# A change to a kernel

A Trainium2 kernel in raw Bass. Each change is traced through the code before it is run; then its result is given, and at the end why.

## The inputs

From the reference program:

~~~python
kernel_name = 'mk_adaln_d2_jaxref_r8_ba14d4'
~~~

The reference program's inputs, by name, type and shape:

~~~text
L0_attn_x: float32 [32, 256, 128]
L0_attn_Wq: float32 [128, 128]
L0_attn_Wk: float32 [128, 128]
L0_attn_Wv: float32 [128, 128]
L0_attn_Wo: float32 [128, 128]
L0_attn_ln_g: float32 [128]
L0_attn_ln_b: float32 [128]
L0_attn_head_scales: float32 [8]
L0_attn_head_dirs: float32 [8, 3]
L0_ffn_gate_w: bfloat16 [32, 128]
L0_ffn_bias: float32 [32]
L0_ffn_W1: bfloat16 [32, 128, 64]
L0_ffn_W3: bfloat16 [32, 128, 64]
L0_ffn_W2: bfloat16 [32, 64, 128]
L0_ffn_sw1: bfloat16 [64, 128]
L0_ffn_sw3: bfloat16 [64, 128]
L0_ffn_sw2: bfloat16 [128, 64]
L0_c: float32 [32, 128]
L0_wmod: float32 [128, 768]
L1_attn_Wk: float32 [128, 128]
L1_attn_bk: float32 [128]
L1_attn_Wq: float32 [128, 128]
L1_attn_bq: float32 [128]
L1_attn_Wv: float32 [128, 128]
L1_attn_bv: float32 [128]
L1_attn_Wbeta: float32 [16, 128]
L1_attn_bbeta: float32 [16]
L1_attn_conv_k: float32 [128, 4]
L1_attn_conv_q: float32 [128, 4]
L1_attn_conv_v: float32 [128, 4]
L1_attn_rms_w: float32 [8]
L1_attn_Wout: float32 [128, 128]
L1_attn_bout: float32 [128]
L1_ffn_norm_scale: float32 [128]
L1_ffn_w_router: float32 [8, 128]
L1_ffn_w_up: float32 [8, 704, 128]
L1_ffn_w_down: float32 [8, 128, 352]
L1_c: float32 [32, 128]
L1_wmod: float32 [128, 768]
~~~

## The kernel

This version passes the check below. Parts that the changes do not touch are left out, as marked.

~~~python
from contextlib import ExitStack
import numpy as np
import concourse.bass as bass
from concourse import mybir
F32 = mybir.dt.float32
BF16 = mybir.dt.bfloat16
U32 = mybir.dt.uint32
ALU = mybir.AluOpType
ACT = mybir.ActivationFunctionType
AX = mybir.AxisListType
B, T, D = 32, 256, 128
N = B * T
LN_EPS = 1e-5
RMS_EPS = 1e-6
CH = 512
# ... lines 16 to 26 left out
E1, HID, K1 = 8, 352, 2
# ... lines 28 to 160 left out
RC = CH // SLOT
class Rstd:
    STEPS = 7
# ... lines 164 to 182 left out
def load_phase(nc, dram, g):
    SIDE = PAR * TILES
    LAST = NCH // PAR - 1
    ROOT = Rstd.STEPS
    with Scope(nc, "load") as s:
        rows = s.sb("rows", [128, 4, PAR, TILES, D])
        unit = s.sb("unit", [128, PAR, TILES, D])
# ... lines 190 to 197 left out
        shift = s.sb("shift", [128, 2, 2 * SIDE])
# ... lines 199 to 202 left out
        c = s.sems("ln_in stats moments v guess newton shift")
        k = [s.sems("rows_in0 rows_in1 rows_in2 rows_in3 unit by_channel modulated by_token unit2 by_channel2 xn x_turned passed", par) for par in range(PAR)]
# ... lines 205 to 207 left out
        both = range(PAR)
# ... lines 209 to 212 left out
        def _(sp):
            for i in range(0, LAST + 1):
                for par in both:
                    if i > 3:
                        sp.wait_ge(k[par].unit, i - 3)
# ... lines 218 to 223 left out
        def _(pe):
# ... lines 225 to 232 left out
            def channels(i):
                for par in both:
                    pe.wait_ge(k[par].unit, i + 1)
# ... lines 236 to 269 left out
        def _(act):
            def modulate(i):
                for par in both:
# ... lines 273 to 276 left out
                    for j in range(BPC):
                        b = batch(i, par, j)
                        last = nc.scalar.activation(h[:, i % 3, par, j * T:(j + 1) * T], channel[par][:, j * T:(j + 1) * T],
                                                    ACT.Identity, scale=g.mod[:, 0, 1, bass.ds(b, 1)],
                                                    bias=g.mod[:, 0, 0, bass.ds(b, 1)])
                    last.then_inc(k[par].modulated, 1)
            def norm2(i):
                run = i + 1
                act.wait_ge(c.shift, run + 1)
                for par in both:
# ... lines 287 to 289 left out
                    for r in range(TILES):
                        j = SIDE + par * TILES + r
                        last = nc.scalar.activation(unit2[:, par, r, :], token[par][:, 128 * r:128 * r + 128], ACT.Identity,
                                                    scale=y[:, run % 2, j:j + 1], bias=shift[:, run % 2, j:j + 1])
                    last.then_inc(k[par].unit2, 1)
            def affine(i):
                for par in both:
                    act.wait_ge(k[par].by_channel2, i + 1)
                    nc.scalar.activation(g.xnT[:, cols(i, par)], channel2[par][:, :], ACT.Identity,
                                         scale=ln[:, 0:1], bias=ln[:, 1:2]).then_inc(k[par].xn, 1)
# ... lines 300 to 308 left out
        def _(dve):
# ... lines 310 to 321 left out
            def roots(run, first, done):
                some = slice(first, 2 * SIDE)
                dve.wait_ge(c.stats, done)
                if run > 0:
                    dve.wait_ge(c.shift, run)
                for j in range(first, 2 * SIDE):
                    last = nc.vector.bn_aggr(moments[:, j, :], stats[:, j, :])
                last.then_inc(c.moments, 1)
                dve.wait_ge(c.moments, run + 1)
                nc.vector.tensor_scalar(v[:, some], moments[:, some, 1], LN_EPS, None, ALU.add).then_inc(c.v, 1)
                dve.wait_ge(c.v, run + 1)
                if run > 1:
                    for par in both:
                        dve.wait_ge(k[par].unit, min(run + 1, LAST + 1))
                        dve.wait_ge(k[par].unit2, run - 1)
                root = y[:, run % 2, some]
                nc.vector.tensor_scalar(root.bitcast(mybir.dt.int32), v[:, some].bitcast(mybir.dt.int32),
                                        -0.5, Rstd.MAGIC, ALU.mult, ALU.add).then_inc(c.guess, 1)
                dve.wait_ge(c.guess, run + 1)
                refine_roots(nc, dve, root, t[:, some], v[:, some], c.newton, ROOT * run)
                dve.wait_ge(c.newton, ROOT * (run + 1))
                nc.vector.scalar_tensor_tensor(shift[:, run % 2, some], moments[:, some, 0], -1.0, root, ALU.mult, ALU.mult)\
                    .then_inc(c.shift, 1)
# ... lines 345 to 365 left out
        def _(pool):
            def norm(i, run, first):
                pool.wait_ge(c.shift, run + 1)
                for par in both:
# ... lines 370 to 376 left out
                    last.then_inc(k[par].unit, 1)
# ... lines 378 to 386 left out
def attention_phase(nc, dram, g):
    with Scope(nc, "attn") as s:
# ... lines 389 to 421 left out
        k = s.sems("w_in cleared ones share_ready q_made k_made v_made rows_made kp_made tq tk q_ready k_ready v_turned"
                   " rows_copied less_qp kp_copied ran_max ran_min ga_made gb_made less_max geo_cols geo_own"
                   " recip coef weighted combined summed out_made x_done")
        by_bank = [s.sems("scored max_read att_exp", n) for n in range(BANKS)]
# ... lines 426 to 429 left out
        def _(sp):
            sp.dma_start(w[:, :, :], dram["w_attn"]).then_inc(k.w_in, 16)
            sp.dma_start(wo[:, :], dram["wo"]).then_inc(k.w_in, 16)
            sp.dma_start(dirs[:, :, :], dram["dirs"]).then_inc(k.w_in, 16)
            sp.dma_start(hs[:, :], dram["hs"]).then_inc(k.w_in, 16)
        @block.tensor
        def _(pe):
            pe.wait_ge(k.w_in, 64)
# ... lines 438 to 464 left out
            def scores(b, par, gr):
                pe.wait_ge(by_group[gr].q_diag, b + 1)
                pe.wait_ge(k.k_ready, b + 1)
                for bank in range(BANKS):
# ... lines 469 to 479 left out
                    last.then_inc(by_bank[bank].scored, 1)
# ... lines 481 to 513 left out
        def _(act):
            act.wait_ge(k.cleared, 2)
            def geo_exps(b, par, gr):
# ... lines 517 to 519 left out
                for n in range(1, KB):
                    nc.scalar.activation(p_geo[:, gr, EARLY_OFF[n]:EARLY_OFF[n + 1]],
                                         kp_wide[:, par, gr, 0:n, :].rearrange("p n i -> p (n i)"), ACT.Exp,
                                         scale=geo_cols[:, par, 0, n, gr:gr + 1], bias=geo_cols[:, par, 1, n, gr:gr + 1])
# ... lines 524 to 535 left out
            def front(b, par):
# ... lines 537 to 542 left out
                nc.scalar.activation(less_qp[:, :], q_rows_ps[:, 0:T], ACT.Copy, scale=-1.0).then_inc(k.less_qp, 1)
# ... lines 544 to 558 left out
        def _(dve):
# ... lines 560 to 564 left out
            dve.wait_ge(k.w_in, 64)
# ... lines 566 to 599 left out
            def read_max(b, gr):
                for bank in range(BANKS):
                    dve.wait_ge(by_bank[bank].scored, GROUPS * b + gr + 1)
# ... lines 603 to 629 left out
            def coefs(b):
# ... lines 631 to 635 left out
                nc.vector.tensor_tensor(grouped, grouped, share[:, :, :].rearrange("p g s -> p (g s)")[:, :, None]
                                        .to_broadcast([128, 2 * GROUPS, KB]), ALU.mult).then_inc(k.coef, 1)
# ... lines 638 to 677 left out
        def _(pool):
# ... lines 679 to 681 left out
            def combine(b):
                pool.wait_ge(k.coef, b + 1)
                nc.gpsimd.tensor_tensor(ow[:, :, :, :].rearrange("p g n d -> p (g n) d"),
                                        oT[:, :, :, 0:DH0].rearrange("p g n d -> p (g n) d"),
                                        coef[:, :, :].rearrange("p g n -> p (g n)")[:, :, None]
                                        .to_broadcast([128, 2 * GROUPS * KB, DH0]), ALU.mult).then_inc(k.weighted, 1)
# ... lines 688 to 692 left out
            def add_turned(b, par):
# ... lines 694 to 699 left out
                if b > 1:
                    for bank in range(BANKS):
                        pool.wait_ge(by_bank[bank].scored, GROUPS * (b - 1))
# ... lines 703 to 709 left out
            def spread_queries(b, par):
                pool.wait_ge(k.q_ready, b + 1)
                for gr in range(GROUPS):
                    if b > 0:
                        for bank in range(BANKS):
                            pool.wait_ge(by_bank[bank].scored, GROUPS * (b - 1) + gr + 1)
# ... lines 716 to 752 left out
    def __call__(self, ins, wait=True):
# ... lines 754 to 762 left out
def route_phase(nc, dram, g):
    SIDE = PAR * TILES
    CHOICES = SIDE * K0
    LAST = NCH // PAR - 1
# ... lines 767 to 769 left out
    with Scope(nc, "route") as s:
        gate_w = s.sb("gate_w", [128, E0], BF16)
        gate_wf = s.sb("gate_wf", [128, E0])
        bias = s.sb("bias", [128, E0])
        iota = s.sb("iota", [128, CAP], BF16)
        before = s.sb("before", [128, 128], BF16)
# ... lines 776 to 779 left out
        unit = s.sb("unit", [128, PAR * CH])
        turned_var = s.sb("turned_var", [128, PAR * RC, SLOT])
        root_v = s.sb("root_v", [128, PAR * RC])
        root_y = s.sb("root_y", [128, PAR * RC])
# ... lines 784 to 805 left out
        mid = s.ps("mid", (128, PAR * CH))
        var = s.ps("var", (128, PAR * CH))
        logits, counts, slots_ps = s.ps("logits"), s.ps("counts"), s.ps("slots_ps")
        c = s.sems("w_in zeroed consts cleared zero_out centered squared var var_turned v guess newton inv unit modulated"
# ... lines 810 to 813 left out
        STEPS = 2 * SIDE + 11
        MASKED = 2 * SIDE + 5
        ROOT = Rstd.STEPS
# ... lines 817 to 822 left out
        def _(sp):
            sp.dma_start(gate_w[:, :], dram["gate_w"]).then_inc(c.w_in, 16)
            sp.dma_start(bias[:, :], dram["gate_bias"].to_broadcast([128, E0])).then_inc(c.w_in, 16)
# ... lines 826 to 831 left out
            for i in range(0, LAST + 1):
                sp.wait_ge(c.rows_read, i + 1)
# ... lines 834 to 840 left out
        def _(pe):
            pe.wait_ge(c.consts, 5)
            nc.tensor.matmul(slots_ps[:, 0:3 * E0], zero_bf[:, :], zero_bf[:, 0:3 * E0], start=True, stop=False)
            def center(i):
                pe.wait_ge(c.unit, i)
# ... lines 846 to 848 left out
            def variance(i):
                pe.wait_ge(c.squared, i + 1)
                pe.wait_ge(c.rows_read, i)
# ... lines 852 to 901 left out
        def _(act):
            def squares(i):
                act.wait_ge(c.centered, i + 1)
                act.wait_ge(c.var, i)
                nc.scalar.activation(sq[:, :], mid[:, :], ACT.Square).then_inc(c.squared, 1)
            def modulate(i):
                act.wait_ge(c.unit, i + 1)
                for j in range(PAR * BPC):
                    b = i * (PAR * BPC) + j
                    last = nc.scalar.activation(g.xnT[:, bass.ds(b * T, T)], unit[:, j * T:(j + 1) * T], ACT.Identity,
                                                scale=g.mod[:, 0, 4, bass.ds(b, 1)], bias=g.mod[:, 0, 3, bass.ds(b, 1)])
# ... lines 913 to 919 left out
            def copy_rows(i):
# ... lines 921 to 923 left out
                nc.scalar.activation(rows[:, i % 2, :, 0:D], var[:, :].rearrange("p (j c) -> p j c", c=D), ACT.Copy).then_inc(c.rows_read, 1)
# ... lines 925 to 969 left out
        def _(dve):
# ... lines 971 to 974 left out
            nc.vector.tensor_copy(before[:, :], g.t("before")).then_inc(c.consts, 1)
            nc.vector.tensor_copy(ones[:, :], g.t("ones")).then_inc(c.consts, 1)
            nc.vector.tensor_copy(iota[:, :], g.t("iota")[:, 0:CAP]).then_inc(c.cleared, 1)
            dve.wait_ge(c.w_in, 32)
            nc.vector.tensor_copy(gate_wf[:, :], gate_w[:, :]).then_inc(c.consts, 1)
            dve.wait_ge(c.cleared, 2)
            def norm(i):
# ... lines 982 to 992 left out
                dve.wait_ge(c.newton, ROOT * (i + 1))
                if i > 0:
                    dve.wait_ge(c.unit, i)
                nc.vector.transpose(inv[:, :].rearrange("p (n i) -> p n i", i=SLOT),
                                    root_y[:, :, None].to_broadcast([128, PAR * RC, SLOT])).then_inc(c.inv, 1)
# ... lines 998 to 1000 left out
                nc.vector.tensor_tensor(unit[:, :], mid[:, :], inv[:, :], ALU.mult).then_inc(c.unit, 1)
# ... lines 1002 to 1035 left out
            def rank(i):
                dve.wait_ge(c.mask, i + 1)
                nc.vector.tensor_tensor(place[:, :, :], counts[:, 0:SIDE * E0].rearrange("p (j e) -> p j e", e=E0),
                                        base[:, None, :].to_broadcast([128, SIDE, E0]), ALU.add).then_inc(c.placed, 1)
# ... lines 1040 to 1073 left out
def experts_phase(nc, dram, g):
    LAST = E0 // PAR - 1
    AHEAD = 8
    with Scope(nc, "exp") as s:
# ... lines 1078 to 1096 left out
        c = s.sems("w_in sw_ready w13 w2 turned x_copied up gate hid down y up_s gate_s hid_s shared x_done added0 added1")
# ... lines 1098 to 1101 left out
        def _(sp):
            sp.dma_start(sw_bf[:, :, :], dram["sw13"]).then_inc(c.w_in, 16)
            sp.dma_start(sw2_bf[:, :], dram["sw2"]).then_inc(c.w_in, 16)
            sp.dma_start(w13_bf[:, :, :], dram["w13"]).then_inc(c.w_in, 16)
            sp.dma_start(w2_bf[:, :, :], dram["w2"]).then_inc(c.w_in, 16)
# ... lines 1107 to 1173 left out
        def _(act):
            def copy_x(i):
                act.wait_ge(c.turned, i + 1)
                act.wait_ge(c.up, i)
                nc.scalar.activation(xgT[:, :, :].rearrange("p n t -> p (n t)"), turned[:, 0:PAR * 128], ACT.Copy).then_inc(c.x_copied, 1)
# ... lines 1179 to 1187 left out
            act.wait_ge(c.w_in, 64)
            nc.scalar.activation(sw2[:, :], sw2_bf[:, :], ACT.Copy).then_inc(c.sw_ready, 1)
            nc.scalar.activation(w2[:, :, :], w2_bf[:, :, :], ACT.Copy).then_inc(c.w2, 1)
# ... lines 1191 to 1198 left out
        def _(dve):
            dve.wait_ge(c.w_in, 64)
# ... lines 1201 to 1233 left out
def project_phase(nc, dram, g):
    LEAD = CONV - 1
    HEADS = H1
    SUMS = PAR * TILES * HEADS
    ROOT = Rstd.STEPS
    SIDE = PAR * TILES
    RING = 4
    with Scope(nc, "proj") as s:
# ... lines 1242 to 1244 left out
        bias = s.sb("bias", [128, 4])
# ... lines 1246 to 1251 left out
        root_y = s.sb("root_y", [128, SIDE + 2 * SUMS])
        root_t = s.sb("root_t", [128, SIDE + 2 * SUMS])
        shift = s.sb("shift", [128, PAR * TILES])
        unit = s.sb("unit", [128, PAR, TILES, D])
# ... lines 1256 to 1266 left out
        sums = s.ps("sums", (128, 512))
        wide = s.ps("wide")
        c = s.sems("w_in wide zeroed picks stats moments norm_v own guess newton shift length inv_made narrow narrow_out"
                   " tapped tap_added")
        k = [s.sems("rows_in summed turned x_added x_out by_token unit by_channel modulated made0 made1 made2 made3"
# ... lines 1272 to 1274 left out
        LAST = NCH // PAR - 1
        cols = lambda i, par: bass.ds(i * (PAR * CH) + par * CH, CH)
        both = range(PAR)
# ... lines 1278 to 1281 left out
        def _(sp):
            for dst, name in ((w[:, :, :], "w1_qkv"), (wb[:, :], "w_beta"), (bias[:, :], "b1"), (taps[:, :, :], "taps")):
                sp.dma_start(dst, dram[name]).then_inc(c.w_in, 16)
# ... lines 1285 to 1297 left out
        def _(pe):
# ... lines 1299 to 1314 left out
            def channels(i):
                for par in both:
                    pe.wait_ge(k[par].unit, i + 1)
# ... lines 1318 to 1344 left out
            def sum_squares(i, n):
                if n == 0 and i > 0:
                    pe.wait_ge(c.own, i)
                for par in both:
                    pe.wait_ge((k[par].sq0, k[par].sq1)[n], i + 1)
                    for r in range(TILES):
                        first = n * SUMS + par * TILES + r
                        last = nc.tensor.matmul(sums[:, first:first + SUMS - PAR * TILES + 1:PAR * TILES], sq[:, par, 128 * r:128 * r + 128],
# ... lines 1353 to 1409 left out
        def _(act):
            act.wait_ge(c.wide, 2)
            act.wait_ge(c.zeroed, 1)
            def norm(i):
                act.wait_ge(c.shift, i + 1)
                for par in both:
# ... lines 1416 to 1418 left out
                    for r in range(TILES):
                        j = par * TILES + r
                        last = nc.scalar.activation(unit[:, par, r, :], front[par][:, 128 * r:128 * r + 128], ACT.Identity,
                                                    scale=root_y[:, j:j + 1], bias=shift[:, j:j + 1])
                    last.then_inc(k[par].unit, 1)
            def modulate(i):
                for par in both:
# ... lines 1426 to 1428 left out
                    for j in range(BPC):
                        b = i * (PAR * BPC) + par * BPC + j
                        last = nc.scalar.activation(h3[:, par, j * T:(j + 1) * T], front[par][:, j * T:(j + 1) * T],
                                                    ACT.Identity, scale=g.mod[:, 1, 1, bass.ds(b, 1)],
                                                    bias=g.mod[:, 1, 0, bass.ds(b, 1)])
                    last.then_inc(k[par].modulated, 1)
            def pads(i, n):
                for par in both:
# ... lines 1437 to 1444 left out
                    nc.scalar.activation(pad[:, par, n, :, LEAD:LEAD + T], result[:, :].rearrange("p (b t) -> p b t", t=T),
                                         ACT.Identity, bias=bias[:, n:n + 1])
                    nc.scalar.activation(kept[n][:, cols(i, par)], result[:, :], ACT.Identity, scale=taps[:, n, LEAD:CONV],
                                         bias=last_bias[:, n:n + 1])\
# ... lines 1449 to 1458 left out
            def rates(i):
                for par in both:
# ... lines 1461 to 1464 left out
                    nc.scalar.activation(rate[:, i % 2, par, :], made[2 + par][:, :], ACT.Sigmoid, bias=bias[:, 3:4])\
# ... lines 1466 to 1472 left out
            def narrow(i):
# ... lines 1474 to 1477 left out
                nc.scalar.activation(inv_t[:, :, :].rearrange("p n t -> p (n t)"), wide[:, 0:256], ACT.Copy).then_inc(c.narrow_out, 1)
            def tap_values(i):
                for tap in range(LEAD):
                    for par in both:
# ... lines 1482 to 1485 left out
                        nc.scalar.activation(tapped[:, use % RING], pad[:, par, 2, :, tap:tap + T], ACT.Copy,
                                             scale=taps[:, 2, tap:tap + 1]).then_inc(c.tapped, 1)
# ... lines 1488 to 1508 left out
        def _(dve):
            nc.vector.memset(pad[:, :, :, :, 0:LEAD], 0.0).then_inc(c.zeroed, 1)
            dve.wait_ge(c.w_in, 64)
            nc.vector.tensor_copy(wb_wide[:, :, :], wb[:, :, None].to_broadcast([128, H1, DH1])).then_inc(c.wide, 1)
            nc.vector.tensor_tensor(last_bias[:, :], bias[:, 0:3], taps[:, :, LEAD], ALU.mult).then_inc(c.wide, 1)
# ... lines 1514 to 1522 left out
            def statistics(i):
# ... lines 1524 to 1529 left out
                if i > 0:
                    for par in both:
                        dve.wait_ge(k[par].unit, i)
# ... lines 1533 to 1535 left out
            def roots(run, norm, lengths):
                some = slice(0 if norm is not None else SIDE, SIDE + 2 * SUMS if lengths is not None else SIDE)
                if norm is not None:
                    dve.wait_ge(c.moments, norm + 1)
                    nc.vector.tensor_scalar(root_v[:, 0:SIDE], moments[:, :, 1], LN_EPS, None, ALU.add).then_inc(c.norm_v, 1)
                    dve.wait_ge(c.norm_v, norm + 1)
                if lengths is not None:
                    for par in both:
                        dve.wait_ge(k[par].sums0, lengths + 1)
                        dve.wait_ge(k[par].sums1, lengths + 1)
                    if lengths > 0:
                        dve.wait_ge(c.length, 3 * lengths)
                    nc.vector.tensor_scalar(root_v[:, SIDE:], sums[:, 0:2 * SUMS], 1e-30, None, ALU.max).then_inc(c.own, 1)
                    dve.wait_ge(c.own, lengths + 1)
                nc.vector.tensor_scalar(root_y[:, some].bitcast(mybir.dt.int32), root_v[:, some].bitcast(mybir.dt.int32),
                                        -0.5, Rstd.MAGIC, ALU.mult, ALU.add).then_inc(c.guess, 1)
                dve.wait_ge(c.guess, run + 1)
                refine_roots(nc, dve, root_y[:, some], root_t[:, some], root_v[:, some], c.newton, ROOT * run)
                dve.wait_ge(c.newton, ROOT * (run + 1))
                if norm is not None:
                    nc.vector.scalar_tensor_tensor(shift[:, :], moments[:, :, 0], -1.0, root_y[:, 0:SIDE], ALU.mult, ALU.mult)\
                        .then_inc(c.shift, 1)
# ... lines 1558 to 1568 left out
            def invert(i):
# ... lines 1570 to 1572 left out
                nc.vector.tensor_tensor(flat, root_v[:, SIDE:], root_y[:, SIDE:], ALU.mult).then_inc(c.length, 1)
# ... lines 1574 to 1579 left out
                nc.vector.tensor_tensor(queries, queries, g.t("inv_weight_t")[:, None, :]
                                        .to_broadcast([128, HEADS * PAR * BPC, T // 128]), ALU.mult).then_inc(c.inv_made, 1)
            def scale(i, n, par):
# ... lines 1583 to 1585 left out
            def scales(i):
                scale(i, 0, 0)
                scale(i, 0, 1)
                scale(i, 1, 1)
                scale(i, 1, 0)
            add_experts(0)
            statistics(0)
            roots(0, 0, None)
            for i in range(0, LAST + 1):
# ... lines 1595 to 1599 left out
                roots(i + 1, i + 1 if i < LAST else None, i - 1 if i > 0 else None)
# ... lines 1601 to 1605 left out
            roots(LAST + 2, None, LAST)
# ... lines 1607 to 1655 left out
def delta_phase(nc, dram, g):
# ... lines 1657 to 1661 left out
    QUAD = 4
# ... lines 1663 to 1668 left out
    with Scope(nc, "delta") as s:
        W = s.sb("W", [128, RING, DH1, B])
        sW = s.sb("sW", [128, RING, COLS])
        A = s.sb("A", [128, 8, COLS])
# ... lines 1673 to 1753 left out
        def _(act):
            def rates(i, group):
# ... lines 1756 to 1759 left out
                nc.scalar.activation(b_ps[group % 2][:, 0:GT * B].rearrange("p (t b) -> p t b", b=B),
                                     by_token(g.bT, first, GT), ACT.Copy).then_inc(k.b_in, 1)
            def own_values(group, d):
# ... lines 1763 to 1765 left out
                ins = nc.scalar.activation(v_own[:, group % AHEAD, d], by_token(g.vT, GT * group, GT), ACT.Copy,
                                           scale=g.t("less_own")[:, d:d + 1])
                if d == DH1 - 1:
                    ins.then_inc(k.v_in, 1)
            def scale(step):
# ... lines 1771 to 1773 left out
                nc.scalar.activation(sW[:, step % RING, :], W[:, step % RING].rearrange("p d b -> p (d b)"), ACT.Copy,
                                     scale=g.t("step")[:, bass.ds(step, 1)]).then_inc(k.scaled, 1)
            def evacuate(quad, parity):
                act.wait_ge(k.out_made, quad + 1)
                nc.scalar.activation(by_token(g.vT, QUAD * quad, QUAD),
                                     out_ps[parity][:, 0:QUAD * B].rearrange("p (t b) -> p t b", b=B), ACT.Copy)\
# ... lines 1780 to 1787 left out
            def body(i):
                for pp in range(8):
# ... lines 1790 to 1796 left out
                    if pair > 0:
                        scale(2 * pair - 2)
                        scale(2 * pair - 1)
# ... lines 1800 to 1802 left out
            scale(T - 2)
            scale(T - 1)
# ... lines 1805 to 1807 left out
        def _(dve):
# ... lines 1809 to 1822 left out
            def product(i, pp, h):
# ... lines 1824 to 1828 left out
                state = W[:, (2 * pp - 1) % RING, :, some(h)][:, None, :, :].to_broadcast([128, 2, DH1, HALF])
                rate = b_ps[pp // 4][:, 2 * (pp % 4) * B:(2 * (pp % 4) + 2) * B].rearrange("p (t b) -> p t b", b=B)
                nc.vector.tensor_tensor(m1[:, h], state, rate[:, :, None, some(h)].to_broadcast([128, 2, DH1, HALF]),
                                        ALU.mult).then_inc(by_half[h].m1, 1)
            def change(i, pp, h):
                pair = 8 * i + pp
                dve.wait_ge(by_half[h].u, pair + 1)
                key = by_token(g.kT, 2 * pair, 2)[:, :, None, some(h)].to_broadcast([128, 2, DH1, HALF])
# ... lines 1837 to 1869 left out
        def _(pool):
# ... lines 1871 to 1877 left out
            def body(i):
                for t in range(BODY):
# ... lines 1880 to 1886 left out
                    if t % QUAD == QUAD - 1:
# ... lines 1888 to 1892 left out
                        sums = A[:, first:first + QUAD].rearrange("p t (d b) -> p t d b", d=DH1)
                        query = by_token(g.qT, step - (QUAD - 1), QUAD)[:, :, None, :].to_broadcast([128, QUAD, DH1, B])
                        nc.gpsimd.tensor_tensor(m3[:, t // QUAD % 2], sums, query, ALU.mult).then_inc(k.m3, 1)
            bodies(pool, body)
def mix_phase(nc, dram, g):
    I32 = mybir.dt.int32
    HEADS = H1
    SIDE = PAR * TILES
    ROOT = Rstd.STEPS
    RMS, NORM, HEAD = slice(0, SIDE), slice(SIDE, 2 * SIDE), slice(2 * SIDE, 2 * SIDE + SIDE * HEADS)
# ... lines 1903 to 1905 left out
    LAST = NCH // PAR - 1
    PIECES = 4
    with Scope(nc, "mix") as s:
# ... lines 1909 to 1915 left out
        root_y = s.sb("root_y", [128, 2, HEAD.stop])
        root_t = s.sb("root_t", [128, HEAD.stop])
        shift = s.sb("shift", [128, 2, SIDE])
# ... lines 1919 to 1921 left out
        mixed = s.sb("mixed", [128, PAR, CH])
        unit = s.sb("unit", [128, PAR, TILES, D])
# ... lines 1924 to 1937 left out
        before = s.sb("before", [128, 128], BF16)
# ... lines 1939 to 1952 left out
        place_of = s.sb("place_of", [128, SIDE, K1])
        base = s.sb("base", [128, E1])
        mid = [s.ps(f"mid{par}") for par in range(PAR)]
        front = [s.ps(f"front{par}") for par in range(PAR)]
        rowt = [s.ps(f"rowt{par}") for par in range(PAR)]
        small = s.ps("small")
        sums = s.ps("sums")
        head_sums, narrow_ps, row_sums = sums[:, 0:128], sums[:, 128:256], sums[:, 256:256 + SIDE]
        logits, counts = small[:, 0:SIDE * E1], small[:, SIDE * E1:(2 * SIDE + 1) * E1]
        c = s.sems("w_in w_ready x_first x_rest up_in up_scaled down_in consts picks region filled spare_in fills_in table ids_made"
                   " heads heads_read row_sums sums_read norm_v guess newton shift stats moments narrow narrow_out"
                   " logits scored route mask placed counted owned ranked exp named slots")
        k = [s.sems("sq0 wide on out_made mixed x_added by_token unit by_channel modulated sq2 turned rows_read skipped",
                    par) for par in range(PAR)]
        sent = list(s.sems("sent_even sent_odd").values())
        block = s.block()
        cols = lambda i, par: bass.ds(i * (PAR * CH) + par * CH, CH)
        both = range(PAR)
        @block.sync
        def _(sp):
            for dst, name in ((w_out[:, :], "w1_out"), (router[:, :], "router"), (per_channel[:, :], "cols1")):
                sp.dma_start(dst, dram[name]).then_inc(c.w_in, 16)
# ... lines 1975 to 1988 left out
        @block.tensor
        def _(pe):
            pe.wait_ge(c.w_ready, 2)
            pe.wait_ge(c.consts, 5)
# ... lines 1993 to 2000 stand in the diff
                        first = par * TILES + r
                        last = nc.tensor.matmul(head_sums[:, first:first + 128 - SIDE + 1:SIDE], sq[:, 0, par, 128 * r:128 * r + 128],
                                                g.t("same_head")[:, 0:128:DH1], start=True, stop=True)
                last.then_inc(c.heads, 1)
            def narrow(i):
                pe.wait_ge(c.newton, ROOT * (i + 1))
                if i > 0:
                    pe.wait_ge(c.narrow_out, i)
                nc.tensor.transpose(narrow_ps, root_y[:, i % 2, HEAD], g.t("ident")).then_inc(c.narrow, 1)
            def widen(i):
                pe.wait_ge(c.narrow_out, i + 1)
                for par in both:
                    if i > 0:
                        pe.wait_ge(k[par].mixed, i)
                    for r in range(TILES):
                        last = nc.tensor.matmul(mid[par][:, 128 * r:128 * r + 128], pick[:, par * TILES + r, :], inv_t[:, :],
                                                start=True, stop=True)
                    last.then_inc(k[par].wide, 1)
            def project_out(i, par):
                pe.wait_ge(k[par].on, i + 1)
                nc.tensor.matmul(mid[par][:, :], w_out[:, :], on[:, par, :], start=True, stop=True).then_inc(k[par].out_made, 1)
# ... lines 2022 to 2030 left out
            def channels(i, par):
                pe.wait_ge(k[par].unit, i + 1)
                for r in range(TILES):
                    last = nc.tensor.transpose(front[par][:, 128 * r:128 * r + 128], unit[:, par, r, :], g.t("ident"))
                last.then_inc(k[par].by_channel, 1)
            def router_and_rows(i):
                if i > 0:
                    pe.wait_ge(c.counted, i)
                for par in both:
                    pe.wait_ge(k[par].modulated, i + 1)
                    if i > 0:
                        pe.wait_ge(k[par].rows_read, i)
# ... lines 2043 to 2048 left out
            def sum_rows(i):
                if i > 0:
                    pe.wait_ge(c.sums_read, i)
                for par in both:
                    pe.wait_ge(k[par].sq2, i + 1)
                    for r in range(TILES):
                        j = par * TILES + r
                        last = nc.tensor.matmul(row_sums[:, j:j + 1], sq[:, 1, par, 128 * r:128 * r + 128],
                                                g.t("ones")[:, 0:1], start=True, stop=True)
                last.then_inc(c.row_sums, 1)
            def count(i):
# ... lines 2060 to 2063 left out
                flat = mask[:, :, :].rearrange("p j e -> p (j e)")
                WIDTH = (SIDE + 1) * E1
                nc.tensor.matmul(counts, before[:, :], flat, start=True, stop=False)
                for d in range(1, SIDE + 1):
                    last = nc.tensor.matmul(counts[:, d * E1:WIDTH], ones[:, :], flat[:, 0:WIDTH - d * E1],
# ... lines 2069 to 2089 stand in the diff
                    back(b + 1)
                if 0 <= b <= LAST:
                    sum_rows(b)
# ... lines 2093 to 2099 stand in the diff
                for par in both:
                    nc.scalar.activation(sq[:, 0, par, :], g.vT[:, cols(i, par)], ACT.Square).then_inc(k[par].sq0, 1)
            def narrow(i):
                act.wait_ge(c.narrow, i + 1)
                if i > 0:
                    for par in both:
                        act.wait_ge(k[par].wide, i)
                nc.scalar.activation(inv_t[:, :], narrow_ps, ACT.Copy).then_inc(c.narrow_out, 1)
            def norm(i):
                act.wait_ge(c.shift, i + 1)
                for par in both:
                    act.wait_ge(k[par].by_token, i + 1)
                    if i > 0:
                        act.wait_ge(k[par].by_channel, i)
# ... lines 2114 to 2121 stand in the diff
                if i > 0:
                    act.wait_ge(k[par].x_added, i)
                nc.scalar.activation(mixed[:, par, :], mid[par][:, :], ACT.Identity, bias=per_channel[:, 1:2])\
                    .then_inc(k[par].mixed, 1)
            def modulate(i, par):
# ... lines 2127 to 2130 left out
                for j in range(BPC):
                    b = i * (PAR * BPC) + par * BPC + j
                    last = nc.scalar.activation(h4[:, par, j * T:(j + 1) * T], front[par][:, j * T:(j + 1) * T],
                                                ACT.Identity, scale=g.mod[:, 1, 4, bass.ds(b, 1)],
                                                bias=g.mod[:, 1, 3, bass.ds(b, 1)])
                last.then_inc(k[par].modulated, 1)
            def square(i):
                if i > 0:
                    act.wait_ge(c.row_sums, i)
                for par in both:
                    act.wait_ge(k[par].modulated, i + 1)
# ... lines 2142 to 2148 stand in the diff
                        act.wait_ge(done, 16 * SIDE * K1 // 2 * (i - 1))
                for r in range(TILES):
# ... lines 2151 to 2157 stand in the diff
                nc.scalar.activation(ex[:, :, :], less[:, :, :], ACT.Exp).then_inc(c.exp, 1)
            def scale_up(n):
                if n == 0:
                    act.wait_ge(c.up_in, 16)
                some = g.w_up[:, n * (2 * E1 // PIECES):(n + 1) * (2 * E1 // PIECES), :]
# ... lines 2163 to 2168 stand in the diff
                if 0 <= b <= LAST:
                    norm(b)
                if b >= 1:
                    copy_rows(b - 1, 0)
                for par in both:
# ... lines 2174 to 2176 left out
                        modulate(b, par)
                if 0 <= b <= LAST:
                    square(b)
                if b >= 1:
                    copy_rows(b - 1, 1)
# ... lines 2182 to 2189 stand in the diff
            nc.vector.tensor_scalar(w_out[:, :], w_out[:, :], per_channel[:, 0:1], None, ALU.mult).then_inc(c.w_ready, 1)
            nc.vector.tensor_scalar(router[:, :], router[:, :], per_channel[:, 2:3], None, ALU.mult).then_inc(c.w_ready, 1)
            nc.vector.tensor_copy(before[:, :], g.t("before")).then_inc(c.consts, 1)
            nc.vector.tensor_copy(ones[:, :], g.t("ones")).then_inc(c.consts, 1)
# ... lines 2194 to 2198 left out
            def roots(run, heads, norm, rms):
                some = slice(RMS.start if rms is not None else NORM.start if norm is not None else HEAD.start,
                             HEAD.stop if heads is not None else NORM.stop if norm is not None else RMS.stop)
                now = run % 2
                if run > 0:
                    dve.wait_ge(c.newton, ROOT * run)
                if rms is not None:
                    dve.wait_ge(c.row_sums, rms + 1)
                    nc.vector.tensor_scalar(root_v[:, RMS], row_sums, 1.0 / D, RMS_EPS, ALU.mult, ALU.add).then_inc(c.sums_read, 1)
                    dve.wait_ge(c.sums_read, rms + 1)
                if norm is not None:
                    dve.wait_ge(c.moments, norm + 1)
                    nc.vector.tensor_scalar(root_v[:, NORM], moments[:, :, 1], LN_EPS, None, ALU.add).then_inc(c.norm_v, 1)
                    dve.wait_ge(c.norm_v, norm + 1)
                if heads is not None:
                    dve.wait_ge(c.heads, heads + 1)
                    nc.vector.tensor_scalar(root_v[:, HEAD], head_sums, 1.0 / DH1, RMS_EPS, ALU.mult, ALU.add)\
                        .then_inc(c.heads_read, 1)
                    dve.wait_ge(c.heads_read, heads + 1)
# ... lines 2218 to 2227 stand in the diff
                dve.wait_ge(c.guess, run + 1)
                refine_roots(nc, dve, y, root_t[:, some], root_v[:, some], c.newton, ROOT * run)
                dve.wait_ge(c.newton, ROOT * (run + 1))
                if norm is not None:
                    nc.vector.scalar_tensor_tensor(shift[:, now, :], moments[:, :, 0], -1.0, root_y[:, now, NORM], ALU.mult, ALU.mult)\
                        .then_inc(c.shift, 1)
            def scale_heads(i):
                for par in both:
                    dve.wait_ge(k[par].wide, i + 1)
                    if i > 0:
                        dve.wait_ge(k[par].out_made, i)
                    nc.vector.tensor_tensor(on[:, par, :], mid[par][:, :], g.vT[:, cols(i, par)], ALU.mult).then_inc(k[par].on, 1)
            def add_mixed(i):
                dve.wait_ge(c.x_first if i == 0 else c.x_rest, 16)
                for par in both:
                    dve.wait_ge(k[par].mixed, i + 1)
                    for j in range(BPC):
                        b = i * (PAR * BPC) + par * BPC + j
                        x = g.keptT[:, bass.ds(b * T, T)]
                        last = nc.vector.scalar_tensor_tensor(x, mixed[:, par, j * T:(j + 1) * T],
                                                              g.mod[:, 1, 2, bass.ds(b, 1)], x, ALU.mult, ALU.add)
                    last.then_inc(k[par].x_added, 1)
# ... lines 2250 to 2267 left out
                                                              g.mod[:, 1, 5, bass.ds(b, 1)], x, ALU.mult, ALU.add)
                    last.then_inc(k[par].skipped, 1)
            def choose(i):
                then = Chain(dve, c.route, ROUTE, i)
# ... lines 2272 to 2278 stand in the diff
                    then(nc.vector.tensor_tensor(tied[:, :, :], scores[:, :, :], best[:, :, n:n + 1].to_broadcast([128, SIDE, E1]),
                                                 ALU.is_equal))
                    then(nc.vector.tensor_tensor(tied[:, :, :], tied[:, :, :], from_end[:, None, :].to_broadcast([128, SIDE, E1]),
                                                 ALU.mult))
                    if n == 0:
                        if i > 0:
                            dve.wait_ge(c.exp, i)
                        then(nc.vector.tensor_tensor(less[:, :, 0:E1], scores[:, :, :], best[:, :, 0:1].to_broadcast([128, SIDE, E1]),
                                                     ALU.subtract), wait=False)
                    then(nc.vector.tensor_reduce(first[:, :], tied[:, :, :], AX.X, ALU.max))
                    then(nc.vector.tensor_tensor(onehot[:, :, n, :], tied[:, :, :], first[:, :, None].to_broadcast([128, SIDE, E1]),
# ... lines 2290 to 2293 left out
                then(nc.vector.tensor_tensor(less[:, :, E1:E1 + K1], best[:, :, :], best[:, :, 0:1].to_broadcast([128, SIDE, K1]),
# ... lines 2295 to 2297 left out
                with nc.allow_low_precision(reason="sums of one-hot rows are 0 or 1"):
                    then(nc.vector.tensor_tensor(mask[:, 0:SIDE, :], onehot[:, :, 0, :], onehot[:, :, 1, :], ALU.add), wait=False)
                return then
            def rank(i):
# ... lines 2302 to 2304 left out
                nc.vector.tensor_tensor(place[:, :, :], counts[:, 0:SIDE * E1].rearrange("p (j e) -> p j e", e=E1),
                                        base[:, None, :].to_broadcast([128, SIDE, E1]), ALU.add).then_inc(c.placed, 1)
                dve.wait_ge(c.placed, i + 1)
                nc.vector.tensor_tensor(base[:, :], base[:, :], counts[:, SIDE * E1:(SIDE + 1) * E1], ALU.add).then_inc(c.counted, 1)
                nc.vector.tensor_tensor(own[:, :, :, :], onehot[:, :, :, :], place[:, :, None, :].to_broadcast([128, SIDE, K1, E1]),
# ... lines 2310 to 2314 left out
            def share(i, then):
# ... lines 2316 to 2318 left out
                then(nc.vector.tensor_tensor(g.gate1[:, tiles(i), :], ex[:, :, E1:E1 + K1], total[:, :, None].to_broadcast([128, SIDE, K1]),
                                             ALU.mult))
            def tile_table():
# ... lines 2322 to 2330 left out
                table(nc.vector.tensor_tensor(past[:, :, :], g.t("iota")[:, :, None].to_broadcast([128, TILES1, E1]),
                                              ends[:, None, :].to_broadcast([128, TILES1, E1]), ALU.is_ge))
                table(nc.vector.tensor_reduce(of_tile[:, :], past[:, :, :], AX.X, ALU.add))
                table(nc.vector.tensor_scalar(g.tile_expert[:, :], of_tile[:, :], E1 - 1.0, None, ALU.min), wait=False)
# ... lines 2335 to 2351 stand in the diff
                    statistics(b + 1)
                if 0 <= b <= LAST:
                    skip(b)
        @block.gpsimd
        def _(pool):
# ... lines 2357 to 2369 left out
            def send(i):
# ... lines 2371 to 2381 left out
                for par in both:
                    pool.wait_ge(k[par].rows_read, i + 1)
# ... lines 2384 to 2395 left out
def ffn_phase(nc, dram, g):
# ... lines 2397 to 2401 left out
    with Scope(nc, "ffn") as s:
# ... lines 2403 to 2470 left out
        def _(act):
            def copy_x(n):
# ... lines 2473 to 2476 left out
                nc.scalar.activation(xgT[:, n % 4, :], x_ps[par][:, 0:128], ACT.Copy).then_inc(k[par].x_copied, 1)
            def bring_gate(n):
# ... lines 2479 to 2481 left out
                nc.scalar.activation(w_up[:, n % 4, 1, 0:HID], g.w_up[:, bass.ds(e * 2 + 1, 1), :].rearrange("c o h -> c (o h)"),
                                     ACT.Copy).then_inc(k[n % 2].w_gate, 1)
# ... lines 2484 to 2529 left out
def combine_phase(nc, dram, g, out):
    with Scope(nc, "comb") as s:
        rows = s.sb("rows", [128, PAR, K1, TILES, D])
        part = s.sb("part", [128, PAR, K1, TILES, D])
        mixed = s.sb("mixed", [128, PAR, TILES, D])
# ... lines 2535 to 2538 left out
        k = [s.sems("in0 in1 part0 part1 mixed turned y back copied out", par) for par in range(PAR)]
# ... lines 2540 to 2542 left out
        both = range(PAR)
# ... lines 2544 to 2553 left out
        def _(pe):
            for i in range(0, NCH // PAR):
                for par in both:
                    pe.wait_ge(k[par].mixed, i + 1)
                    pe.wait_ge(k[par].y, i)
                    for r in range(TILES):
                        last = nc.tensor.transpose(by_channel[par][:, 128 * r:128 * r + 128], mixed[:, par, r, :], g.t("ident"))
# ... lines 2561 to 2569 left out
        def _(act):
            for i in range(0, NCH // PAR):
                for par in both:
                    act.wait_ge(k[par].back, i + 1)
                    act.wait_ge(k[par].out, 16 * i)
                    nc.scalar.activation(done[:, par].rearrange("p r c -> p (r c)"), by_row[par][:, :], ACT.Copy)\
# ... lines 2576 to 2582 left out
        def _(dve):
            for i in range(0, NCH // PAR):
                for c in range(K1):
                    for par in both:
                        dve.wait_ge((k[par].in0, k[par].in1)[c], 16 * (i + 1))
                        share = g.gate1[:, bass.ds(i * (PAR * TILES) + par * TILES, TILES), c:c + 1]
                        nc.vector.tensor_tensor(part[:, par, c], rows[:, par, c], share.to_broadcast([128, TILES, D]), ALU.mult)\
                            .then_inc((k[par].part0, k[par].part1)[c], 1)
                for par in both:
# ... lines 2592 to 2594 left out
                    nc.vector.tensor_tensor(mixed[:, par], part[:, par, 0], part[:, par, 1], ALU.add).then_inc(k[par].mixed, 1)
# ... lines 2596 to 2648 left out
def build(nc, dram, out):
# ... lines 2650 to 2652 left out
    with ExitStack() as ctx:
# ... lines 2654 to 2661 left out
        g.mod = ctx.enter_context(nc.sbuf_tensor("mod", [128, 2, 6, B], F32))
# ... lines 2663 to 2702 left out
~~~

## The check

Each version is built for the chip and then run in the instruction-level simulator with its race detector on. The run must end, and the outputs must be finite and agree with the reference within bounds. A version can fail by a data race, a semaphore race, a deadlock, NaN or inf, wrong values, a read of memory that it has not written, or a refusal by the build. The simulator fills memory that was never written with NaN and refuses most reads of bytes that still belong to an earlier tile.

## Change 1, to the kernel above

~~~diff
--- before.py
+++ after.py
@@ -1993,8 +1993,8 @@
             def sum_heads(i):
                 if i > 0:
                     pe.wait_ge(c.heads_read, i)
-                if i > 2:
-                    pe.wait_ge(c.sums_read, i - 2)
+                if i > 3:
+                    pe.wait_ge(c.sums_read, i - 3)
                 for par in both:
                     pe.wait_ge(k[par].sq0, i + 1)
                     for r in range(TILES):
@@ -2069,21 +2069,20 @@
                                             start=False, stop=d == SIDE)
                 last.then_inc(c.mask, 1)
             sum_heads(0)
+            sum_heads(1)
             for b in range(-1, LAST + 2):
                 if b + 1 <= LAST:
                     if b == -1:
                         pe.wait_ge(c.picks, SIDE)
                     narrow(b + 1)
                     widen(b + 1)
-                if b == -1:
-                    sum_heads(1)
                 for par in both:
                     if b + 1 <= LAST:
                         project_out(b + 1, par)
                     if 0 <= b <= LAST:
                         channels(b, par)
-                if b >= 0 and b + 2 <= LAST:
-                    sum_heads(b + 2)
+                if b + 3 <= LAST:
+                    sum_heads(b + 3)
                 if b >= 1:
                     count(b - 1)
                 if b + 1 <= LAST:
@@ -2093,7 +2092,6 @@
                     router_and_rows(b)
         @block.scalar
         def _(act):
-            act.wait_ge(c.w_in, 48)
             def head_squares(i):
                 if i > 0:
                     act.wait_ge(c.heads, i)
@@ -2114,8 +2112,8 @@
                     for r in range(TILES):
                         j = par * TILES + r
                         last = nc.scalar.activation(unit[:, par, r, :], front[par][:, 128 * r:128 * r + 128], ACT.Identity,
-                                                    scale=root_y[:, (i + 1) % 2, SIDE + j:SIDE + j + 1],
-                                                    bias=shift[:, (i + 1) % 2, j:j + 1])
+                                                    scale=root_y[:, i % 2, SIDE + j:SIDE + j + 1],
+                                                    bias=shift[:, i % 2, j:j + 1])
                     last.then_inc(k[par].unit, 1)
             def add_bias(i, par):
                 act.wait_ge(k[par].out_made, i + 1)
@@ -2142,7 +2140,7 @@
                     nc.scalar.activation(sq[:, 1, par, :], h4[:, par, :], ACT.Square).then_inc(k[par].sq2, 1)
             def copy_rows(i, par):
                 if par == 0:
-                    act.wait_ge(c.newton, ROOT * (i + 3))
+                    act.wait_ge(c.newton, ROOT * (i + 4))
                 act.wait_ge(k[par].turned, i + 1)
                 if i > 1:
                     for done in sent:
@@ -2151,7 +2149,7 @@
                     j = par * TILES + r
                     last = nc.scalar.activation(rows[:, i % 2, par, r, :, 0:D],
                                                 rowt[par][:, None, 128 * r:128 * r + 128].to_broadcast([128, K1, D]),
-                                                ACT.Copy, scale=root_y[:, i % 2, j:j + 1])
+                                                ACT.Copy, scale=root_y[:, (i + 1) % 2, j:j + 1])
                 last.then_inc(k[par].rows_read, 1)
             def exps(i):
                 act.wait_ge(c.route, ROUTE * i + MASKED)
@@ -2163,6 +2161,8 @@
                 nc.scalar.activation(some, some, ACT.Copy, scale=per_channel[:, 2:3]).then_inc(c.up_scaled, 1)
             head_squares(0)
             head_squares(1)
+            head_squares(2)
+            act.wait_ge(c.w_in, 48)
             for b in range(-1, LAST + 2):
                 if b + 1 <= LAST:
                     narrow(b + 1)
@@ -2182,8 +2182,8 @@
                     exps(b - 1)
                 if 0 <= b < PIECES:
                     scale_up(b)
-                if b + 3 <= LAST:
-                    head_squares(b + 3)
+                if b + 4 <= LAST:
+                    head_squares(b + 4)
         @block.vector
         def _(dve):
             dve.wait_ge(c.w_in, 48)
@@ -2218,10 +2218,10 @@
                 if run > 1:
                     dve.wait_ge(c.narrow, min(run - 1, LAST + 1))
                     for par in both:
-                        if run > 2:
-                            dve.wait_ge(k[par].unit, min(run - 2, LAST + 1))
                         if run > 3:
-                            dve.wait_ge(k[par].rows_read, run - 3)
+                            dve.wait_ge(k[par].unit, min(run - 3, LAST + 1))
+                        if run > 4:
+                            dve.wait_ge(k[par].rows_read, run - 4)
                 y = root_y[:, now, some]
                 nc.vector.tensor_scalar(y.bitcast(I32), root_v[:, some].bitcast(I32), -0.5, Rstd.MAGIC, ALU.mult, ALU.add)\
                     .then_inc(c.guess, 1)
@@ -2272,7 +2272,7 @@
                 for par in both:
                     dve.wait_ge(k[par].turned, i + 1)
                 nc.vector.tensor_tensor(score[:, :, :], logits.rearrange("p (j e) -> p j e", e=E1),
-                                        root_y[:, i % 2, RMS][:, :, None].to_broadcast([128, SIDE, E1]), ALU.mult).then_inc(c.scored, 1)
+                                        root_y[:, (i + 1) % 2, RMS][:, :, None].to_broadcast([128, SIDE, E1]), ALU.mult).then_inc(c.scored, 1)
                 dve.wait_ge(c.scored, i + 1)
                 def first_best(scores, n):
                     then(nc.vector.tensor_reduce(best[:, :, n], scores[:, :, :], AX.X, ALU.max))
@@ -2335,17 +2335,23 @@
                 table(nc.vector.tensor_tensor(past[:, :, :], past[:, :, :], jump[:, None, :].to_broadcast([128, TILES1, E1]), ALU.mult))
                 table(nc.vector.tensor_reduce(first_row[:, :], past[:, :, :], AX.X, ALU.add))
                 table(nc.vector.scalar_tensor_tensor(g.tile_row[:, :], g.t("iota"), 128.0, first_row[:, :], ALU.mult, ALU.add))
+            def round_of_roots(b):
+                roots(b + 2, b + 2 if b + 2 <= LAST else None, b if 0 <= b <= LAST else None, b - 1 if b >= 1 else None)
+            round_of_roots(-2)
             for b in range(-1, LAST + 2):
-                roots(b + 1, b + 1 if b + 1 <= LAST else None, b if 0 <= b <= LAST else None, b - 1 if b >= 1 else None)
+                if b >= 0:
+                    round_of_roots(b)
+                if b + 1 <= LAST:
+                    scale_heads(b + 1)
+                if b == -1:
+                    round_of_roots(b)
                 then = choose(b - 1) if b >= 1 else None
                 if b + 1 <= LAST:
-                    scale_heads(b + 1)
+                    add_mixed(b + 1)
                 if b >= 1:
                     rank(b - 1)
                 if b == LAST + 1:
                     tile_table()
-                if b + 1 <= LAST:
-                    add_mixed(b + 1)
                 if b >= 1:
                     share(b - 1, then)
                 if b + 1 <= LAST:
~~~

### Trace

1. Hunks in order.
- PE `sum_heads`: the `c.sums_read` wait goes from `i - 2` when i > 2 to `i - 3` when i > 3. It writes `head_sums`, a slice of bank `sums`.
- PE loop: `sum_heads(1)` moves before the loop, and `sum_heads(b + 2)` becomes `sum_heads(b + 3)`, starting at b = -1.
- ACT: the `c.w_in` wait moves below the head squares.
- ACT `norm`: parity of `root_y` and `shift` changes from (i+1)%2 to i%2.
- ACT `copy_rows`: the newton wait becomes ROOT*(i+4), parity (i+1)%2.
- ACT: `head_squares(2)` is added before the loop, `b + 3` becomes `b + 4`.
- DVE `roots`: the unit and rows_read waits move one run later.
- DVE `choose`: RMS parity is (i+1)%2.
- DVE loop: run is b+2, and a round for b = -2 is added. At b = -1 `scale_heads(0)` precedes the round; `scale_heads` moves before `choose` and `add_mixed` before `rank`.

2. Constants: N = 8192 and CH = 512 give NCH = 16. The layout uses pairs (PAR = 2, as `rows` and the two-way lists suggest), so LAST = 7. Runs are 0 (b = -2) to 10 (b = 8). Run r holds heads r, norm r-2 and rms r-3. Run 0: heads 0. Run 2: heads 2, norm 0. Run 3: heads 3, norm 1, rms 0. Run 8: norm 6, rms 5. Run 10: rms 7. The `some` slices cover each combination contiguously.

3. Do the parities match? Norm i is made in run i+2, parity i%2, which `norm` reads. Rms i is made in run i+3, parity (i+1)%2, which `choose` and `copy_rows` read. Heads i stay at i%2 in `narrow`. `copy_rows(i)` waits for ROOT*(i+4), which is run i+3 finished. The values line up.

4. Can run r overwrite values still wanted from run r-2? Heads r-2 is covered by `c.narrow` >= r-1. Norm r-4 is covered by `unit` >= r-3, which also protects `shift[:, now]`. Rms r-5 is covered by `rows_read` >= r-4. At r = 5: unit 2 covers norm 1, rows_read 1 covers rms 0. At r = 10: unit 7 and rows_read 6 suffice. Closed by those counts.

5. Does the deeper lead deadlock? `sum_heads(1)` needs sq0 = 2 and heads_read = 1, from run 0, which needs only `sum_heads(0)`. `head_squares(2)` needs heads = 2. At b = -1, DVE `scale_heads(0)` needs `narrow(0)` and `widen(0)`, which need run 0 and ACT `narrow(0)`; then run 1 reads heads 1, and `sum_heads(2)` gets heads_read = 2. In a middle trip, b = 3: round 3 is run 5, needing row_sums 3 and moments 4, both from earlier trips; `sum_heads(6)` needs heads_read 6 and sums_read 3, both from run 5. ACT `head_squares(7)` needs heads = 7, from `sum_heads(6)`. The last is `sum_heads(7)` at b = 4, with squares made at ACT b = 3. No cycle appears.

6. Does the moved `c.w_in` wait expose an unloaded operand? The hoisted squares read only `g.vT` and write `sq[:, 0]`. `per_channel` is first read in the loop, after the wait. Closed.

7. Does `add_mixed(b+1)` before `rank(b-1)` stall? It needs `mixed`, made by ACT `add_bias` from `out_made`. On PE, `project_out` precedes `count(b-1)`; on ACT, the printed order puts `exps` later. It does not depend on `rank`.

8. Bank `sums` holds three slices: `head_sums, narrow_ps, row_sums = sums[:, 0:128], sums[:, 128:256], ...`. PE writes all three, DVE reads the first and third, ACT reads the second. The Trainium skill's PSUM page says two engines in the same bank and quadrant collide even at disjoint columns, so the guard must be per bank. The `c.sums_read` wait inside `sum_heads`, which never writes `row_sums`, is a guard of that kind.

9. What ordered the bank before? Heads r was written after `widen(r-1)`. DVE read it in run r, and `narrow(r)` waits `ROOT * (r + 1)`, the end of run r. Every DVE read of run r therefore preceded the transpose. ACT's `narrow_ps` read was closed by `widen` waiting on `narrow_out` before later PE writes.

10. What orders it now at the start? `narrow(0)` follows `sum_heads(1)` on PE and needs only run 0. DVE reads heads 1 in run 1, after `scale_heads(0)` has waited for `wide`, hence after `narrow(0)` and ACT's copy. The swap at b = -1 closes this trip.

11. Next trip, b = 0. PE issued `sum_heads(2)` at b = -1, then `narrow(1)`, waiting newton 14 (run 1) and narrow_out 1. DVE starts run 2 before `scale_heads(1)`: it waits newton 14, moments 1 and heads 3, then reads `head_sums`. Its wait on `c.narrow` stands after that read and asks only for 1, which is `narrow(0)`. `narrow(1)` does not wait for heads_read 3, and the read does not wait for narrow 2 or narrow_out 2. So PE's write of `narrow_ps` and ACT's copy of it are both unordered with DVE's read in the same bank, on all 128 partitions.

12. Is it repeated? At b = 1, `narrow(2)` waits for run 2 (newton 21), while DVE's run 3 reads `row_sums` 0 and `head_sums` 3. `sum_rows(0)` releases the DVE read and is followed by little PE work before `narrow(2)`. Wait sums_read 1 stands only in `sum_heads(4)`, after `narrow(2)`. The gap persists through `narrow(7)` against run 8's rms read.

13. Weighing: parities, reuse counts and progress hold. The byte ranges in `sums` are disjoint, so values would likely be right, but bank ordering is lost from `narrow(1)` onward, and the swap protects only `narrow(0)`. Forecast: a PSUM bank conflict between PE or ACT on `narrow_ps` and DVE on `head_sums` or `row_sums`; what remains uncertain is whether the detector judges by bank for each such pair.

Verdict before the run: it fails with a data race (chance of passing: 30 in 100).

### Result

The version failed with a data race.

~~~text
PsumBankConflict: PSUM bank conflict (core 0): DVE READ(mix_sums) and the earlier PE WRITE(mix_sums) both use PSUM bank 7, partitions 0-31, and nothing orders them: the earlier instruction is PE instruction #4138 and engine DVE is only synchronized with PE instructions through #4137.
Prior Instruction I-22125 :  PE Matmult wait:S[mix_narrow_out]>=1 out=[dt.float32@mix_sums_set+128:[[512, 128], [1, 128]]] in=[dt.float32@tables_sb_set:[[2944, 128], [1, 128]], dt.float32@mix_root_y_set+160:[[288, 128], [1, 128]]] start_tensor_calc=True stop_tensor_calc=True is_transpose=True tile_size=(128, 128) tile_position=(0, 0)  update:S[mix_narrow]++1
Current Instruction I-23356 : DVE TensorScalarPtr wait:S[mix_heads]>=3 out=[dt.float32@mix_root_v_set+16:[[144, 128], [1, 128]]] in=[dt.float32@mix_sums_set:[[512, 128], [1, 128]], 0.125, 0.000001] op0=AluOpType.mult reverse0=False op1=AluOpType.add reverse1=False apply_transpose=False is_tensor_scalar_addr=False is_scalar_tensor_tensor=False is_tensor_tensor_scan=False negate_second_output=False  update:S[mix_heads_read]++1
~~~

## Trying a fix

Steps 11 and 12 found it: the PE Matmult signalling `mix_narrow` (#4138) and DVE's `heads>=3` read share bank 7 unordered, DVE knowing PE only through #4137. Run r must wait for `narrow_out` r, capped at `LAST + 1`, before either `sums` read, covering PE and ACT.

~~~diff
--- before.py
+++ after.py
@@ -2203,4 +2203,5 @@
                 if run > 0:
                     dve.wait_ge(c.newton, ROOT * run)
+                    dve.wait_ge(c.narrow_out, min(run, LAST + 1))
                 if rms is not None:
                     dve.wait_ge(c.row_sums, rms + 1)
~~~

ACT's copy follows `narrow(r - 1)`, so its count r orders both before run r's reads. That transpose needs only run r-1, so no cycle appears; run 1 already follows `wide`. `sum_heads` waits for `heads_read`, and `sum_rows(b)` follows run b+2 through `shift` and the modulated rows. The cap of 8 serves runs 9 and 10. The remaining risk is a second conflict in left-out lines, hidden until now. Chance of passing: 86 in 100.

The patched version passed the check.

The run confirms the wait; the patched version was not run on a chip. It cures the fault: the transpose and ACT's copy now precede both `sums` reads. Given up is their overlap with those reads and with the steps of the same run behind them and, in run 2, with the `norm_v` step that stands ahead of its heads read. The later `c.narrow` wait is now implied. The forecast's path to `sum_rows(b)` rests on printed lines: ACT's `norm(b)` waits for `c.shift` >= b + 1, which run b+2 signals, and stands ahead of `square(b)`, whose `sq2` count `sum_rows(b)` waits for.

## Why change 1 failed

Before the change, `sum_heads(b + 2)` followed `narrow(b + 1)` on PE, so the heads count that DVE waited for implied the transpose of the same trip. The deciding rule is in the Trainium skill's PSUM page: two engines on one bank and quadrant collide even at disjoint columns. By that page, a chip on which the two overlap raises `PSUM_COLLISION` and can return wrong reads. No chip run is given.

The trace in hindsight. The forecast was right. Step 11 decided it and names the reported pair, with counts that hold.

Step 12 has a false detail: "Wait sums_read 1 stands only in `sum_heads(4)`". `sum_rows(1)` also waits for `c.sums_read` >= 1. Both come after `narrow(2)` on PE, so the gap found there stands.

Step 7 relied on left-out lines for the place of the `add_bias` call. The result settles step 13's doubt for the PE pair: the checker judges by bank. ACT's copy against DVE's read, and the later rounds in step 12, were not reported on their own; the patched version orders them with the same wait and passed.

To carry over. When a producer is hoisted one round ahead on an in-order PE queue, list the other accesses in its PSUM bank and quadrants whose completion its semaphore used to imply, and check that each is still ordered with the consumer's read, even at disjoint columns.
